# A change to a kernel

A Trainium2 kernel in Tile for eight cores. Each change is traced through the code before it is run; then its result is given, and at the end why.

## The reference

~~~python
import numpy as np
import jax
import jax.numpy as jnp
def _softmax(x, axis=-1):
    return jax.nn.softmax(x, axis=axis)
def _gelu(x):
    return jax.nn.gelu(x, approximate=True)
def _silu(x):
    return jax.nn.silu(x)
def _sigmoid(x):
    return jax.nn.sigmoid(x)
def _layernorm(x, axis=-1, eps=1e-05):
    m = jnp.mean(x, axis=axis, keepdims=True)
    v = jnp.var(x, axis=axis, keepdims=True)
    return (x - m) / jnp.sqrt(v + eps)
def _scatter_add(tgt, idx, src, axis=0):
    return tgt.at[idx].add(src)
def _segment_sum(src, seg, n):
    return jax.ops.segment_sum(src, seg, n)
kernel_name = 'mk_macaron_d1_jaxref_r4_0c7779'
def setup_float32(seed: int=0):
    np.random.seed(seed)
    _w = jnp.asarray
    def _L0_attn_setup():
        import math
        import jax, jax.numpy as jnp
        import numpy as np
        D_MODEL = 256
        N_HEADS = 16
        D_K = D_MODEL // N_HEADS
        D_C = 64
        B, S = (2, 512)
        key = jax.random.key(0)
        ks = jax.random.split(key, 7)
        sd = lambda fan_in: 1.0 / math.sqrt(fan_in)
        return {'x': jax.random.normal(ks[0], (B, S, D_MODEL), dtype=jnp.float32), 'W_dq': jax.random.uniform(ks[1], (D_MODEL, D_C), minval=-sd(D_MODEL), maxval=sd(D_MODEL), dtype=jnp.float32), 'W_uq': jax.random.uniform(ks[2], (D_C, N_HEADS * D_K), minval=-sd(D_C), maxval=sd(D_C), dtype=jnp.float32), 'W_dkv': jax.random.uniform(ks[3], (D_MODEL, D_C), minval=-sd(D_MODEL), maxval=sd(D_MODEL), dtype=jnp.float32), 'W_uk': jax.random.uniform(ks[4], (D_C, N_HEADS * D_K), minval=-sd(D_C), maxval=sd(D_C), dtype=jnp.float32), 'W_uv': jax.random.uniform(ks[5], (D_C, N_HEADS * D_K), minval=-sd(D_C), maxval=sd(D_C), dtype=jnp.float32), 'W_o': jax.random.uniform(ks[6], (N_HEADS * D_K, D_MODEL), minval=-sd(N_HEADS * D_K), maxval=sd(N_HEADS * D_K), dtype=jnp.float32)}
    _L0_attn_in = _L0_attn_setup()
    def _L0_ffn_setup():
        import jax, jax.numpy as jnp
        import numpy as np
        E = 8
        K = 2
        S = 1
        THRESHOLD = 0.7
        NORM_TOPK = True
        H = 256
        F = 256
        B, SEQ = (2, 256)
        key = jax.random.key(0)
        k1, k2, k3, k4, k5 = jax.random.split(key, 5)
        hidden_states = jax.random.normal(k1, (B, SEQ, H), jnp.float32)
        gate_weight = jax.random.normal(k2, (E, H), jnp.float32) * 0.02
        gate_up_proj = jax.random.normal(k3, (E, 2 * F, H), jnp.float32) * 0.02
        down_proj = jax.random.normal(k4, (E, H, F), jnp.float32) * 0.02
        sim = jax.random.uniform(k5, (E, E), jnp.float32)
        sim = (sim + sim.T) / 2.0
        sim = sim.at[jnp.arange(E), jnp.arange(E)].set(1.0)
        return {'hidden_states': hidden_states, 'gate_weight': gate_weight, 'gate_up_proj': gate_up_proj, 'down_proj': down_proj, 'similarity_matrix': sim}
    _L0_ffn_in = _L0_ffn_setup()
    _d = {'L0_attn_x': _L0_attn_in['x'], 'L0_attn_W_dq': _L0_attn_in['W_dq'], 'L0_attn_W_uq': _L0_attn_in['W_uq'], 'L0_attn_W_dkv': _L0_attn_in['W_dkv'], 'L0_attn_W_uk': _L0_attn_in['W_uk'], 'L0_attn_W_uv': _L0_attn_in['W_uv'], 'L0_attn_W_o': _L0_attn_in['W_o'], 'L0_ffn_gate_weight': _L0_ffn_in['gate_weight'], 'L0_ffn_gate_up_proj': _L0_ffn_in['gate_up_proj'], 'L0_ffn_down_proj': _L0_ffn_in['down_proj'], 'L0_ffn_similarity_matrix': _L0_ffn_in['similarity_matrix']}
    _x0 = _d['L0_attn_x']
    _d['L0_attn_x'] = jax.random.normal(jax.random.fold_in(jax.random.key(0), 1), (4, 1024, 256), dtype=_x0.dtype)
    del _x0
    return _d
def reference_float32(L0_attn_x, L0_attn_W_dq, L0_attn_W_uq, L0_attn_W_dkv, L0_attn_W_uk, L0_attn_W_uv, L0_attn_W_o, L0_ffn_gate_weight, L0_ffn_gate_up_proj, L0_ffn_down_proj, L0_ffn_similarity_matrix):
    def _L0_attn_ref(x, W_dq, W_uq, W_dkv, W_uk, W_uv, W_o):
        import math
        import jax, jax.numpy as jnp
        import numpy as np
        D_MODEL = 256
        N_HEADS = 16
        D_K = D_MODEL // N_HEADS
        D_C = 64
        B, S = (2, 512)
        Bx, Sx, _ = x.shape
        c_q = x @ W_dq
        Q = (c_q @ W_uq).reshape(Bx, Sx, N_HEADS, D_K)
        c_kv = x @ W_dkv
        K = (c_kv @ W_uk).reshape(Bx, Sx, N_HEADS, D_K)
        V = (c_kv @ W_uv).reshape(Bx, Sx, N_HEADS, D_K)
        scores = jnp.einsum('bqhd,bkhd->bhqk', Q, K) / math.sqrt(D_K)
        causal = jnp.tril(jnp.ones((Sx, Sx), dtype=bool))
        scores = jnp.where(causal, scores, -jnp.inf)
        attn = jax.nn.softmax(scores, axis=-1)
        out = jnp.einsum('bhqk,bkhd->bqhd', attn, V).reshape(Bx, Sx, N_HEADS * D_K)
        return out @ W_o
    def _L0_ffn_ref(hidden_states, gate_weight, gate_up_proj, down_proj, similarity_matrix):
        import jax, jax.numpy as jnp
        import numpy as np
        E = 8
        K = 2
        S = 1
        THRESHOLD = 0.7
        NORM_TOPK = True
        H = 256
        F = 256
        B, SEQ = (2, 256)
        b, s, h = hidden_states.shape
        x = hidden_states.reshape(-1, h)
        N = x.shape[0]
        logits = x @ gate_weight.T
        probs = jax.nn.softmax(logits.astype(jnp.float32), axis=-1)
        top_w, top_i = jax.lax.top_k(probs, K)
        if NORM_TOPK:
            top_w = top_w / jnp.clip(jnp.sum(top_w, -1, keepdims=True), 1e-12)
        primary_mask = jnp.zeros((E,), bool).at[top_i[:, :S].reshape(-1)].set(True)
        sim = jnp.where(primary_mask[None, :], similarity_matrix.astype(jnp.float32), -jnp.inf)
        best_j = jnp.argmax(sim, axis=-1)
        best_sim = jnp.max(sim, axis=-1)
        ids = jnp.arange(E)
        expert_map = jnp.where(~primary_mask & (best_sim >= THRESHOLD), best_j, ids)
        rerouted = expert_map[top_i]
        rows = jnp.arange(N)[:, None]
        dense = jnp.zeros((N, E), top_w.dtype).at[rows, rerouted].add(top_w)
        fw, fi = jax.lax.top_k(dense, K)
        combine = jnp.zeros((N, E), fw.dtype).at[rows, fi].add(jnp.where(fw > 0, fw, 0.0))
        gu = jnp.einsum('nh,efh->enf', x, gate_up_proj)
        g, u = jnp.split(gu, 2, axis=-1)
        hmid = jax.nn.silu(g) * u
        y = jnp.einsum('enf,ehf->enh', hmid, down_proj)
        out = jnp.einsum('ne,enh->nh', combine, y)
        return out.reshape(b, s, h)
    x = L0_attn_x
    x = x + 0.5 * _L0_ffn_ref(_layernorm(x, axis=-1), L0_ffn_gate_weight, L0_ffn_gate_up_proj, L0_ffn_down_proj, L0_ffn_similarity_matrix)
    x = x + _L0_attn_ref(_layernorm(x, axis=-1), L0_attn_W_dq, L0_attn_W_uq, L0_attn_W_dkv, L0_attn_W_uk, L0_attn_W_uv, L0_attn_W_o)
    x = x + 0.5 * _L0_ffn_ref(_layernorm(x, axis=-1), L0_ffn_gate_weight, L0_ffn_gate_up_proj, L0_ffn_down_proj, L0_ffn_similarity_matrix)
    return x
_drawn_inputs = setup_float32
def setup_float32(seed=0):
    import zlib
    import numpy as np
    out = dict(_drawn_inputs(seed))
    spreads = {}
    factors = {'L0_attn_W_dq': 8.0,
     'L0_attn_W_uq': 8.0,
     'L0_attn_W_dkv': 3.416,
     'L0_attn_W_uk': 8.0,
     'L0_attn_W_uv': 3.472,
     'L0_attn_W_o': 3.519,
     'L0_ffn_gate_weight': 5.39,
     'L0_ffn_gate_up_proj': 4.695,
     'L0_ffn_down_proj': 4.695}
    for name, (base, spread) in spreads.items():
        noise = np.random.default_rng([zlib.crc32(name.encode()), seed]).standard_normal(out[name].shape)
        drawn = base * np.exp(spread * noise) if base else spread * noise
        out[name] = jnp.asarray(drawn.astype(out[name].dtype))
    for name, factor in factors.items():
        out[name] = (out[name] * factor).astype(out[name].dtype)
    return out
def setup_inputs():
    return {k: jnp.asarray(v).astype(jnp.bfloat16) for k, v in setup_float32(0).items()}
def reference(**inputs):
    out = reference_float32(**{k: v.astype(jnp.float32) for k, v in inputs.items()})
    return jax.tree.map(lambda v: v.astype(jnp.bfloat16), out)
~~~

## The kernel

This version passes the check below.

~~~python
from collections import deque
import numpy as np
import concourse.bass as bass
from concourse import mybir
F16 = mybir.dt.float16
BF = mybir.dt.bfloat16
F32 = mybir.dt.float32
U32 = mybir.dt.uint32
ALU = mybir.AluOpType
ACT = mybir.ActivationFunctionType
AX = mybir.AxisListType
GROUPS = [list(range(8))]
BIG = 60000.0
def input_shard_spec():
    return {"L0_attn_x": (("core_a", "core_b"), None, None)}
class K:
    pass
def load_consts(k):
    nc, cp = k.nc, k.cp
    pid = nc.partition_id()
    k.par = pid % 2
    k.bat = pid // 2
    x = k.ins["L0_attn_x"]
    k.x = cp.tile([128, 4, 256], BF, name="x")
    xv = x[0].rearrange("(t i p) d -> p i t d", t=4, i=128, p=2)
    nc.sync.dma_start(out=k.x[:, 0:2], in_=xv[bass.ds(k.par, 1), :, 0:2].squeeze(0))
    nc.scalar.dma_start(out=k.x[:, 2:4], in_=xv[bass.ds(k.par, 1), :, 2:4].squeeze(0))
    cst = np.zeros((128, 521), np.float16)
    cst[:, 0:128] = np.eye(128)
    cst[:, 256:264] = np.arange(8)
    cst[16::32, 264] = 1.0
    for q in range(64):
        cst[q, 265 + q : 521 : 64] = 1.0
    cc = cp.tile([128, 521], F16, name="cst")
    nc.sync.dma_start(out=cc[:], in_=nc.inline_tensor(cst, name="c_cst")[:, :])
    k.id16 = cc[:, 0:128]
    k.sel = cc[:, 265:521]
    k.idb = cp.tile([128, 128], BF, name="idb")
    nc.vector.tensor_copy(k.idb[:], k.id16)
    k.mhalf = cp.tile([128, 4], F32, name="mhalf")
    nc.vector.memset(k.mhalf[:], -0.5)
    warm = cp.tile([128, 4], F32, name="warm")
    nc.scalar.activation(warm[:], k.mhalf[:], ACT.Silu)
    k.Vaug = cp.tile([128, 8, 16, 17], F16, name="Vaug")
    nc.vector.memset(k.Vaug[:, :, :, 16:17], 1.0)
    k.P = []
    for Tp in range(2):
        p = cp.tile([128, 2, 8, 4, 128], F16, name=f"P{Tp}")
        nc.vector.memset(p[:, :, 0, :, 0:64], 0.0)
        k.P.append(p)
    k.KT = cp.tile([128, 4, 4, 1024], F16, name="KT")
    k.L = []
    for Tp in range(2):
        q = cp.tile([128, 2, 128], F16, name=f"L{Tp}")
        nc.vector.memset(q[:], 0.0)
        k.L.append(q)
    k.Wuk = cp.tile([64, 16, 32], BF, name="Wukp")
    k.Wuq = cp.tile([128, 16, 32], BF, name="Wuqp")
    nc.vector.memset(k.Wuk[:], 0.0)
    nc.vector.memset(k.Wuq[:], 0.0)
    k.zero = cp.tile([128, 512], F16, name="zero")
    nc.vector.memset(k.zero[:], 0.0)
    g, d = k.ins["L0_ffn_gate_up_proj"], k.ins["L0_ffn_down_proj"]
    gw = cp.tile([8, 256], BF, name="gw")
    nc.scalar.dma_start(out=gw[:], in_=k.ins["L0_ffn_gate_weight"][:, :])
    k.wg, k.wdn = [], []
    for e in range(0, 8, 2):
        wn = k.wp.tile([128, 2, 4, 256], BF, tag="wng", name="wng", bufs=4)
        nc.sync.dma_start(out=wn[:], in_=g[e : e + 2].rearrange("e (t p) h -> p e t h", p=128))
        k.wg += [wn[:, 0], wn[:, 1]]
    for e in range(0, 8, 4):
        wn = k.wp.tile([128, 4, 2, 256], BF, name="wnd", bufs=2)
        nc.sync.dma_start(out=wn[:], in_=d[e : e + 4].rearrange("e (t p) f -> p e t f", p=128))
        k.wdn += [wn[:, i] for i in range(4)]
    k.sim = cp.tile([8, 8], BF, name="sim")
    nc.sync.dma_start(out=k.sim[:], in_=k.ins["L0_ffn_similarity_matrix"][:, :])
    k.gw = gw
    k.wgT = cp.tile([128, 8, 2, 512], BF, name="wgT")
    k.wdT = cp.tile([128, 8, 2, 256], BF, name="wdT")
    k.cc = cc
    k.id32 = cp.tile([8, 8], F32, name="id32")
    nc.vector.tensor_copy(k.id32[:], k.id16[0:8, 0:8])
    k.iota8 = cp.tile([128, 8], F32, name="iota8")
    nc.vector.tensor_copy(k.iota8[:], cc[:, 256:264])
    k.kbias = cp.tile([128, 1], F32, name="kbias")
    nc.vector.tensor_copy(k.kbias[:], cc[:, 264:265])
    k.ones = cp.tile([128, 16], F16, name="ones")
    nc.vector.memset(k.ones[:], 1.0)
def gate_T(k):
    nc, cp = k.nc, k.cp
    mean = cp.tile([8, 1], F32, name="gmean")
    nc.vector.tensor_reduce(mean[:], k.gw[:], axis=AX.X, op=ALU.add)
    nc.vector.tensor_scalar(mean[:], mean[:], 1.0 / 256, None, ALU.mult)
    gc = cp.tile([8, 256], F32, name="gc")
    nc.vector.tensor_scalar(gc[:], k.gw[:], mean[:], None, ALU.subtract)
    gh = cp.tile([8, 2, 256], F16, name="gh")
    nc.vector.tensor_copy(gh[:, 0], gc[:])
    nc.vector.tensor_tensor(gh[:, 1], gc[:], gh[:, 0], ALU.subtract)
    k.gT = cp.tile([128, 2, 2, 8], F16, name="gT")
    gp = k.sm.tile([128, 2, 2, 8], F16, tag="sm", name="gp")
    for i in range(2):
        for hk in range(2):
            nc.tensor.transpose(gp[:, i, hk], gh[:, i, 128 * hk : 128 * hk + 128], k.id16[0:8, 0:8])
    nc.vector.tensor_copy(k.gT[:], gp[:])
def attn_consts(k):
    nc, cp = k.nc, k.cp
    for T in range(4):
        for g in range(4):
            nc.gpsimd.memset(k.KT[:, T, g].bitcast(F32), 0.0)
    m = np.zeros((2, 128, 640), np.float16)
    q, kk = np.arange(64)[:, None], np.arange(128)[None, :]
    for p in range(2):
        one = np.where(2 * (kk % 64) + kk // 64 > 2 * q + p, -BIG, 0.0).astype(np.float16)
        m[p, 0:64, 256:384] = one
        m[p, 0:64, 384:512] = -BIG
        m[p, 64:128, 384:512] = one
        m[p, :, 512:640] = np.tile(one, (2, 1))
    mk = cp.tile([128, 640], F16, name="mask")
    mt = nc.inline_tensor(m, name="c_mask")
    nc.sync.dma_start(out=mk[:], in_=mt[bass.ds(k.par, 1), :, :].squeeze(0))
    k.mrow = mk[:, 0:512]
    k.maskq = mk[:, 512:640]
    k.Wd = cp.tile([128, 2, 128], BF, name="Wdc")
    nc.gpsimd.dma_start(out=k.Wd[:, :, 0:64], in_=k.ins["L0_attn_W_dkv"].rearrange("(t p) c -> p t c", p=128))
    nc.gpsimd.dma_start(out=k.Wd[:, :, 64:128], in_=k.ins["L0_attn_W_dq"].rearrange("(t p) c -> p t c", p=128))
    wuk = cp.tile([64, 256], BF, name="wuk")
    wuq = cp.tile([128, 256], BF, name="wuq")
    k.wuv = cp.tile([64, 256], BF, name="wuv")
    nc.sync.dma_start(out=wuk[:], in_=k.ins["L0_attn_W_uk"][:, :])
    nc.sync.dma_start(out=wuq[64:128, :], in_=k.ins["L0_attn_W_uq"][:, :])
    nc.sync.dma_start(out=k.wuv[:], in_=k.ins["L0_attn_W_uv"][:, :])
    k.wo = cp.tile([128, 2, 256], BF, name="wo")
    nc.sync.dma_start(out=k.wo[:], in_=k.ins["L0_attn_W_o"].rearrange("(t p) c -> p t c", p=128))
    nc.gpsimd.tensor_copy(k.Wuk[:, :, 0:16], wuk.rearrange("p (h d) -> p h d", d=16))
    nc.gpsimd.tensor_scalar(
        k.Wuq[64:128, :, 0:16], wuq[64:128, :].rearrange("p (h d) -> p h d", d=16), 0.25, 1.0, ALU.mult, ALU.mult
    )
def transpose_expert(k, e):
    nc = k.nc
    pg = k.mm.tile([128, 2, 512], BF, tag="mm", name="pg")
    for hk in range(2):
        for t in range(4):
            nc.tensor.transpose(pg[:, hk, 128 * t : 128 * t + 128], k.wg[e][:, t, 128 * hk : 128 * hk + 128], k.idb[:])
    if e % 2:
        nc.vector.tensor_copy(k.wgT[:, e], pg[:])
    else:
        nc.scalar.copy(k.wgT[:, e], pg[:])
def transpose_down(k, e):
    nc = k.nc
    pd = k.mm.tile([128, 2, 2, 256], BF, tag="mm", name="pd")
    for i in range(2):
        for fk in range(2):
            for t in range(2):
                nc.tensor.transpose(
                    pd[:, i, fk, 128 * t : 128 * t + 128], k.wdn[e + i][:, t, 128 * fk : 128 * fk + 128], k.idb[:]
                )
    nc.vector.tensor_copy(k.wdT[:, e : e + 2], pd[:])
class LN:
    def __init__(self, k, src, ts):
        nc, wp = k.nc, k.wp
        self.k = k
        mv = wp.tile([128, 2, 2], F32, name="mv", bufs=2)
        for i, t in enumerate(ts):
            st = wp.tile([128, 6], F32, name="st", bufs=2)
            nc.vector.bn_stats(st[:], src[:, t])
            nc.vector.bn_aggr(mv[:, i], st[:])
        rs = self.rs = wp.tile([128, 2], F32, name="rs", bufs=2)
        ve = wp.tile([128, 2], F32, name="ve", bufs=2)
        nc.vector.tensor_scalar(ve[:], mv[:, :, 1], 1e-5, None, ALU.add)
        self.pow = nc.gpsimd.tensor_tensor(rs[:], ve[:], k.mhalf[:, 0:2], ALU.pow)
        self.xh = wp.tile([128, 2, 256], F16, name="xh", bufs=2)
        for i, t in enumerate(ts):
            nc.vector.tensor_scalar(
                self.xh[:, i], src[:, t], mv[:, i, 0:1], rs[:, i : i + 1], ALU.subtract, ALU.mult
            )
    def high(self, copy=None):
        self.hi = transposed(self.k, self.xh, F16, "hT", copy)
        return self
def transposed(k, xh, dt, name, copy=None):
    nc = k.nc
    pt = k.sm.tile([128, 2, 256], dt, tag="sm", name="lnpt")
    xT = k.wp.tile([128, 2, 256], dt, name=name, bufs=2)
    for hk in range(2):
        for t in range(2):
            nc.tensor.transpose(
                pt[:, hk, 128 * t : 128 * t + 128],
                xh[:, t, 128 * hk : 128 * hk + 128],
                k.id16 if dt == F16 else k.idb[:],
            )
    (copy or nc.vector.tensor_copy)(xT[:], pt[:])
    return xT
class Route:
    def __init__(self, k, src, ts, c, W, oh):
        self.k, self.src, self.ts, self.c, self.W, self.oh = k, src, ts, c, W, oh
    def split(self):
        k, nc, wp = self.k, self.k.nc, self.k.wp
        if self.src.dtype == BF:
            return
        t0, t1 = self.ts
        assert t1 > t0
        pair = self.src[:, t0 : t1 + 1 : t1 - t0]
        self.hl = wp.tile([128, 2, 2, 256], F16, name="hl", bufs=1)
        nc.gpsimd.tensor_copy(self.hl[:, 0], pair)
        nc.gpsimd.tensor_tensor(self.hl[:, 1], pair, self.hl[:, 0], ALU.subtract)
    def turn(self, copy=None):
        k = self.k
        if self.src.dtype == BF:
            t0, t1 = self.ts
            self.xT = [transposed(k, self.src[:, t0 : t1 + 1 : t1 - t0], BF, "rT")]
        else:
            self.xT = [transposed(k, self.hl[:, i], F16, "rT", copy) for i in range(2)]
    def choose(self):
        k, nc, wp, c, oh = self.k, self.k.nc, self.k.wp, self.c, self.oh
        lg = k.sm.tile([128, 2, 8], F32, tag="sm", name="lg")
        terms = [(x, i) for x in self.xT for i in range(2)]
        for t in range(2):
            n = 0
            for xT, i in terms:
                for hk in range(2):
                    nc.tensor.matmul(
                        lg[:, t],
                        lhsT=xT[:, hk, 128 * t : 128 * t + 128],
                        rhs=k.gT[:, i, hk],
                        start=n == 0,
                        stop=n == 2 * len(terms) - 1,
                    )
                    n += 1
        ls = wp.tile([128, 2, 8], F32, name="ls", bufs=2)
        nc.vector.tensor_copy(ls[:], lg[:])
        mx = self.mx = wp.tile([128, 2, 8], F32, name="mx8", bufs=2)
        ix = wp.tile([128, 2, 8], U32, name="ix8", bufs=2)
        for t in range(2):
            nc.vector.max(mx[:, t], ls[:, t])
        for t in range(2):
            nc.vector.max_index(ix[:, t], mx[:, t], ls[:, t])
        ixf = self.ixf = wp.tile([128, 2, 2], F32, name="ixf", bufs=2)
        nc.vector.tensor_copy(ixf[:], ix[:, :, 0:2])
        self.io = k.iota8.unsqueeze(1).to_broadcast([128, 2, 8])
        nc.vector.tensor_tensor(
            oh[:, 2 * c : 2 * c + 2], self.io, ixf[:, :, 0:1].to_broadcast([128, 2, 8]), ALU.is_equal
        )
    def weigh(self, rs, WT):
        k, nc, wp, c = self.k, self.k.nc, self.k.wp, self.c
        df = wp.tile([128, 2], F32, name="df", bufs=2)
        nc.gpsimd.tensor_tensor(df[:], self.mx[:, :, 1], self.mx[:, :, 0], ALU.subtract)
        nc.gpsimd.tensor_tensor(df[:], df[:], rs[:], ALU.mult)
        th = wp.tile([128, 2], F32, name="rth", bufs=2)
        nc.scalar.activation(th[:], df[:], ACT.Tanh, scale=0.5)
        oh2 = wp.tile([128, 2, 8], F32, name="oh2", bufs=2)
        nc.vector.tensor_tensor(oh2[:], self.io, self.ixf[:, :, 1:2].to_broadcast([128, 2, 8]), ALU.is_equal)
        w12 = wp.tile([128, 2, 2], F32, name="w12", bufs=2)
        nc.gpsimd.tensor_scalar(w12[:, :, 0], th[:], -1.0, 1.0, ALU.mult, ALU.add)
        nc.gpsimd.tensor_scalar(w12[:, :, 1], th[:], 1.0, None, ALU.add)
        dn = wp.tile([128, 2], F32, name="dn", bufs=2)
        nc.gpsimd.tensor_tensor(dn[:], w12[:, :, 0], w12[:, :, 1], ALU.add)
        nc.gpsimd.tensor_scalar(dn[:], dn[:], 1e-12, None, ALU.max)
        nc.vector.reciprocal(dn[:], dn[:])
        nc.gpsimd.tensor_tensor(w12[:], w12[:], dn.unsqueeze(2).to_broadcast([128, 2, 2]), ALU.mult)
        nc.gpsimd.tensor_tensor(oh2[:], oh2[:], w12[:, :, 1:2].to_broadcast([128, 2, 8]), ALU.mult)
        wa = wp.tile([128, 2, 8], F32, name="wa", bufs=2)
        nc.gpsimd.tensor_tensor(
            wa[:], self.oh[:, 2 * c : 2 * c + 2], w12[:, :, 0:1].to_broadcast([128, 2, 8]), ALU.mult
        )
        nc.gpsimd.tensor_tensor(self.W[:, 2 * c : 2 * c + 2], wa[:], oh2[:], ALU.add)
        pw = k.sm.tile([8, 2, 128], F16, tag="sm", name="pw")
        for t in range(2):
            nc.tensor.transpose(pw[:, t], self.W[:, 2 * c + t], k.id16)
        nc.vector.tensor_copy(WT[:, 256 * c : 256 * c + 256], pw.rearrange("p t q -> p (t q)"))
def primary_exchange(k, oh, name):
    nc, wp = k.nc, k.wp
    pc = k.sm.tile([16, 4, 8], F32, tag="sm", name="pc")
    nc.tensor.matmul(pc[:], lhsT=k.ones[:], rhs=oh[:], start=True, stop=True)
    cnt = wp.tile([16, 8], F32, name=name + "cnt")
    nc.vector.tensor_reduce(cnt[:], pc.rearrange("p t e -> p e t"), axis=AX.X, op=ALU.add)
    allc = wp.tile([16, 8, 8], F32, name=name + "allc")
    with k.tc.collective(replica_groups=GROUPS, shared_outs=[allc[:]], sems=1) as cc:
        inc = cc.remote_dma_broadcast_einops(allc[:], cnt[:], remote_sem=cc.sems[0], repeat="R p f -> S p R f")
        cc.wait_inc(cc.sems[0], inc, acquire=[allc[:]])
    tot = wp.tile([8, 8], F32, name=name + "tot")
    nc.vector.tensor_reduce(tot[:], allc[0:8].rearrange("p r e -> p e r"), axis=AX.X, op=ALU.add)
    prim = wp.tile([8, 8], F32, name=name + "prim")
    nc.gpsimd.tensor_scalar(prim[:], tot[:], 0.5, None, ALU.is_gt)
    pen = wp.tile([8, 8], F32, name=name + "pen")
    nc.gpsimd.tensor_scalar(pen[:], prim[:], -1.0, 1e30, ALU.add, ALU.mult)
    sm = wp.tile([8, 8], F32, name=name + "sm")
    nc.gpsimd.tensor_tensor(sm[:], k.sim[:], prim[:], ALU.mult)
    nc.gpsimd.tensor_tensor(sm[:], sm[:], pen[:], ALU.add)
    bm = wp.tile([8, 8], F32, name=name + "bm")
    bi = wp.tile([8, 8], U32, name=name + "bi")
    nc.vector.max(bm[:], sm[:])
    nc.vector.max_index(bi[:], bm[:], sm[:])
    bj = wp.tile([8, 1], F32, name=name + "bj")
    nc.gpsimd.tensor_copy(bj[:], bi[:, 0:1])
    pself = wp.tile([8, 8], F32, name=name + "pself")
    nc.gpsimd.tensor_tensor(pself[:], prim[:], k.id32[:], ALU.mult)
    own = wp.tile([8, 1], F32, name=name + "own")
    nc.vector.tensor_reduce(own[:], pself[:], axis=AX.X, op=ALU.add)
    cond = wp.tile([8, 1], F32, name=name + "cond")
    nc.gpsimd.tensor_scalar(cond[:], bm[:, 0:1], 0.7, None, ALU.is_ge)
    nown = wp.tile([8, 1], F32, name=name + "nown")
    nc.gpsimd.tensor_scalar(nown[:], own[:], -1.0, -1.0, ALU.add, ALU.mult)
    nc.gpsimd.tensor_tensor(cond[:], cond[:], nown[:], ALU.mult)
    mj = wp.tile([8, 8], F32, name=name + "mj")
    nc.vector.scalar_tensor_tensor(mj[:], k.iota8[0:8, :], bj[:, 0:1], k.id32[:], ALU.is_equal, ALU.subtract)
    nc.vector.scalar_tensor_tensor(mj[:], mj[:], cond[:, 0:1], k.id32[:], ALU.mult, ALU.add)
    mb = wp.tile([8, 8], F16, name=name + "mb")
    nc.vector.tensor_scalar(mb[:], mj[:], 0.25, None, ALU.mult)
    return mb
def moe_gu(k, xT, hu, e, silu):
    nc, wp = k.nc, k.wp
    p = [k.mm.tile([128, 512], F32, tag="mm", name=n) for n in ("g", "u")]
    for s, off in ((0, 0), (1, 256)):
        for fh in range(2):
            for hk in range(2):
                nc.tensor.matmul(
                    p[s][:, 256 * fh : 256 * fh + 256],
                    lhsT=k.wgT[:, e, hk, off + 128 * fh : off + 128 * fh + 128],
                    rhs=xT[:, hk, :],
                    start=hk == 0,
                    stop=hk == 1,
                )
    ho = hu[:, e].rearrange("p a b -> p (a b)")
    if silu:
        sg = wp.tile([128, 512], F32, name="th", bufs=3)
        nc.scalar.activation(sg[:], p[0][:], ACT.Silu)
        nc.vector.scalar_tensor_tensor(ho, sg[:], 2.0, p[1][:], ALU.mult, ALU.mult)
        return
    th = wp.tile([128, 512], F32, name="th", bufs=3)
    nc.scalar.activation(th[:], p[0][:], ACT.Tanh, scale=0.5)
    hg = wp.tile([128, 512], F32, name="hg", bufs=2)
    nc.vector.scalar_tensor_tensor(hg[:], th[:], 1.0, p[0][:], ALU.add, ALU.mult)
    nc.vector.tensor_tensor(ho, hg[:], p[1][:], ALU.mult)
def moe_wb(k, mb, WT, c):
    nc, wp = k.nc, k.wp
    wb = wp.tile([128, 8, 256], F16, tag="wnd", name="wb", bufs=2)
    for q in range(4):
        pb = k.mm.tile([128, 2, 256], F32, tag="mm", name="pb")
        for i in range(2):
            nc.tensor.matmul(
                pb[:, i], lhsT=mb[:, 2 * q + i : 2 * q + i + 1].to_broadcast([8, 128]), rhs=WT[:, 256 * c : 256 * c + 256], start=True, stop=True
            )
        nc.scalar.copy(wb[:, 2 * q : 2 * q + 2], pb[:])
    return wb
def moe_hw(k, hu, wb, on_pool):
    nc, wp = k.nc, k.wp
    hw = [None] * 8
    for e in sorted(range(8), key=lambda e: e not in on_pool):
        hw[e] = wp.tile([128, 2, 256], F16, name=f"hw{e}", bufs=1)
        eng = nc.gpsimd if e in on_pool else nc.vector
        eng.tensor_tensor(hw[e][:], hu[:, e], wb[:, e].unsqueeze(1).to_broadcast([128, 2, 256]), ALU.mult)
    return hw
def moe_down(k, hw, i, out, res):
    nc = k.nc
    acc = k.sm.tile([128, 256], F32, tag="sm", name="acc")
    for e in range(8):
        for fk in range(2):
            nc.tensor.matmul(
                acc[:],
                lhsT=hw[e][:, fk, 128 * i : 128 * i + 128],
                rhs=k.wdT[:, e, fk, :],
                start=e == 0 and fk == 0,
                stop=e == 7 and fk == 1,
            )
    nc.vector.tensor_tensor(out, acc[:], res, ALU.add)
def project_c(k, ln, c, cT, copy):
    nc = k.nc
    pc = k.sm.tile([128, 256], F32, tag="sm", name="pcT")
    for hk in range(2):
        nc.tensor.matmul(pc[:], lhsT=k.Wd[:, hk], rhs=ln.hi[:, hk, :], start=hk == 0, stop=hk == 1)
    copy(cT[:, c], pc[:])
def exchange_c(k, cT, c, crecv):
    with k.tc.collective(replica_groups=GROUPS, shared_outs=[crecv[:]], sems=1) as cc:
        inc = cc.remote_dma_broadcast_einops(
            crecv[:], cT[0:64, c], remote_sem=cc.sems[0], repeat="R p f -> S p R f"
        )
        cc.wait_inc(cc.sems[0], inc, acquire=[crecv[:]])
def build_kv(k, crecv, c):
    nc, wp = k.nc, k.wp
    kvx = wp.tile([64, 4, 2, 64], F16, name="kvx", bufs=2)
    rv = crecv.rearrange("p (b r) f -> p b r f", r=2)[:, bass.ds(k.bat, 1)].squeeze(1)
    nc.gpsimd.tensor_copy(
        kvx.rearrange("p j r t -> p r j t"), rv.rearrange("p r (j t) -> p r j t", t=64)
    )
    kf = kvx.rearrange("p j r t -> p (j r t)")
    kn = wp.tile([128, 4, 512], F16, tag="wng", name="kn", bufs=4)
    for T in range(4):
        pk = k.mm.tile([128, 512], F32, tag="mm", name="pk")
        nc.tensor.matmul(
            pk[:], lhsT=k.Wuk[:, 4 * T : 4 * T + 4].rearrange("p h d -> p (h d)"), rhs=kf[:], start=True, stop=True
        )
        nc.scalar.activation(kn[:, T], pk[:], ACT.Identity, bias=k.kbias[:])
        if T == 1 and c == 0:
            for g in range(4):
                r = slice(32 * g, 32 * g + 32)
                nc.vector.tensor_copy(k.KT[r, 0:2, g, 0:512], kn[r, 0:2])
        elif T == 3:
            for g in range(4):
                r = slice(32 * g, 32 * g + 32)
                o = 0 if c else 2
                nc.sync.dma_start(out=k.KT[r, o:4, g, 512 * c : 512 * c + 512], in_=kn[r, o:4])
    for q in range(2):
        pv = k.mm.tile([128, 2, 256], F32, tag="mm", name="pv")
        for i in range(2):
            o = 256 * q + 128 * i
            nc.tensor.matmul(pv[:, i], lhsT=kf[:, o : o + 128], rhs=k.wuv[:], start=True, stop=True)
        i = 4 * c + 2 * q
        nc.scalar.copy(k.Vaug[:, i : i + 2, :, 0:16], pv.rearrange("p i (h d) -> p i h d", d=16))
def project_q(k, cT, J, Ts, stop):
    nc = k.nc
    c, o, n = J // 2, 128 * (J % 2), len(Ts)
    pq = k.mm.tile([128, n, 128], F32, tag="mm", name="pq")
    for x, T in enumerate(Ts):
        nc.tensor.matmul(
            pq[:, x],
            lhsT=k.Wuq[64:128, 4 * T : 4 * T + 4].rearrange("p h d -> p (h d)"),
            rhs=cT[64:128, c, o : o + 128],
            start=x == 0,
            stop=stop and x == n - 1,
            skip_group_check=True,
        )
    return pq
def queries(k, cT, J):
    pq = project_q(k, cT, J, range(4), True)
    Q = k.wp.tile([128, 4, 128], F16, name="Q1", bufs=2)
    k.nc.scalar.copy(Q[:], pq[:])
    return Q
def queries_max(k, cT, J, Tp):
    nc = k.nc
    pq = project_q(k, cT, J, (2 * Tp, 2 * Tp + 1), False)
    for x in range(2):
        nc.tensor.matmul(pq[:, x], lhsT=k.L[Tp][:, x], rhs=k.id16, start=False, stop=x == 1, skip_group_check=True)
    Q = k.wp.tile([128, 2, 128], F16, name="Q2", bufs=2)
    nc.scalar.copy(Q[:], pq[:])
    return Q
def row_max(k, Q, J, Tp):
    nc, wp = k.nc, k.wp
    n = (2 * J + 2) * 128
    for x in range(2):
        T = 2 * Tp + x
        for g in range(4):
            mt = wp.tile([128, 1], F32, name="mt", bufs=4)
            for s in range(0, n, 512):
                w = min(512, n - s)
                whole = s + w == n
                ps = k.mm.tile([128, 512], F32, tag="mm", name="p1")
                nc.tensor.matmul(ps[:, 0:w], lhsT=Q[:, T], rhs=k.KT[:, T, g, s : s + w], start=True, stop=True)
                junk = wp.tile([128, 512], F16, name="junk", bufs=2)
                nc.vector.tensor_tensor_reduce(
                    out=junk[:, 0:w],
                    in0=ps[:, 0:w],
                    in1=k.mrow[:, 512 - w : 512] if whole else k.zero[:, 0:w],
                    scale=-1.0,
                    scalar=mt[:] if s else 3.0e38,
                    op0=ALU.add,
                    op1=ALU.min,
                    accum_out=k.L[Tp][:, x, 32 * g + 16 : 32 * g + 17] if whole else mt[:],
                )
                yield
def scores_exp(k, Q2, J, Tp):
    nc = k.nc
    for x in range(2):
        for b in range(2 * J + 2):
            i = 2 * J + 1 - b
            lo = 64 if b == 0 else 0
            ps = k.mm.tile([128, 4, 128], F32, tag="mm", name="p2")
            for g in range(4):
                nc.tensor.matmul(
                    ps[:, g, lo:128],
                    lhsT=k.KT[:, 2 * Tp + x, g, 128 * i : 128 * i + 128],
                    rhs=Q2[:, x, lo:128],
                    start=g == 0,
                    stop=b > 1 and g == 3,
                    skip_group_check=True,
                )
            if b < 2:
                nc.tensor.matmul(
                    ps[:, :, lo : lo + 64],
                    lhsT=k.maskq,
                    rhs=k.sel.rearrange("p (g n) -> p g n", g=4),
                    start=False,
                    stop=True,
                    skip_group_check=True,
                )
            nc.scalar.activation(k.P[Tp][:, x, b, :, lo:128], ps[:, :, lo:128], ACT.Exp)
            yield
def attn_out(k, J, Tp, aT):
    nc, wp = k.nc, k.wp
    av = k.sm.tile([128, 8, 17], F32, tag="sm", name="av")
    for x in range(2):
        for g in range(4):
            for b in range(2 * J + 2):
                nc.tensor.matmul(
                    av[:, 4 * x + g],
                    lhsT=k.P[Tp][:, x, b, g],
                    rhs=k.Vaug[:, 2 * J + 1 - b, 8 * Tp + 4 * x + g],
                    start=(x == 0 and g == 0 and b == 0),
                    stop=b == 2 * J + 1,
                    skip_group_check=True,
                )
    rc = wp.tile([128, 8, 1], F32, name="rc", bufs=2)
    nc.vector.reciprocal(rc[:], av[:, :, 16:17])
    at = wp.tile([128, 8, 16], F16, name="at", bufs=2)
    nc.vector.tensor_tensor(at[:], av[:, :, 0:16], rc.to_broadcast([128, 8, 16]), ALU.mult)
    yield 0.6
    pt = k.sm.tile([128, 128], F16, tag="sm", name="atp")
    nc.tensor.transpose(pt[:], at.rearrange("p h d -> p (h d)"), k.id16)
    nc.scalar.copy(aT[:, Tp], pt[:])
    yield 0.6
    if Tp == 1:
        po = k.sm.tile([128, 256], F32, tag="sm", name="po")
        for kt in range(2):
            nc.tensor.matmul(po[:], lhsT=aT[:, kt], rhs=k.wo[:, kt], start=kt == 0, stop=kt == 1)
        nc.vector.tensor_tensor(k.x2[:, J], po[:], k.x1[:, J], ALU.add)
        yield 0.6
def attention(k, cT, before, after, fill, last):
    order = (0, 1, 3, 2)
    stages = [(J, Tp) for J in order for Tp in range(2)]
    ev = []
    def at(t, f):
        ev.append((t, len(ev), f))
    Q1, aT = {}, {}
    fifo = deque(fill)
    gens = {}
    def feed():
        try:
            return next(fifo[0])
        except StopIteration:
            fifo.popleft()
            return 0.0
    def adv(key):
        return lambda: next(gens[key])
    def start(J, Tp):
        if Tp == 0 and J in before:
            need, f = before[J]
            while need():
                feed()
            f()
        i = order.index(J)
        if i == 0 and Tp == 0:
            Q1[J] = queries(k, cT, J)
        if Tp == 1 and i + 1 < 4:
            if order[i + 1] in before:
                while before[order[i + 1]][0]():
                    feed()
            Q1[order[i + 1]] = queries(k, cT, order[i + 1])
        gens[("m", J, Tp)] = row_max(k, Q1[J], J, Tp)
    def start_exp(J, Tp):
        gens[("e", J, Tp)] = scores_exp(k, queries_max(k, cT, J, Tp), J, Tp)
    def out(J, Tp):
        if Tp == 0:
            aT[J] = k.wp.tile([128, 2, 128], F16, name="aT", bufs=2)
        g = attn_out(k, J, Tp, aT[J])
        next(g)
        fifo.append(g)
        if Tp == 1:
            fifo.extend(after.get(J, ()))
    t = 0.0
    ends = []
    for J, Tp in stages:
        at(t, lambda J=J, Tp=Tp: start(J, Tp))
        n = (2 * J + 2) * 128
        for _ in range(8):
            for s in range(0, n, 512):
                at(t + 0.001, adv(("m", J, Tp)))
                t += min(512, n - s) / 960 + 0.08
        ends.append(t)
    for s, (J, Tp) in enumerate(stages):
        t0 = ends[s]
        n = 4 * J + 4
        span = (ends[s + 1] - t0) if s + 1 < len(stages) else 0.0
        d = max(0.5, span / n)
        at(t0 + 0.5, lambda J=J, Tp=Tp: start_exp(J, Tp))
        for i in range(n):
            at(t0 + 1.2 + d * i, adv(("e", J, Tp)))
            if s + 1 == len(stages) and i % 3 == 2:
                at(t0 + 1.2 + d * i, lambda: next(last))
        at(t0 + 1.7 + d * n, lambda J=J, Tp=Tp: out(J, Tp))
    clock = 0.0
    for t, _, f in sorted(ev, key=lambda e: e[:2]):
        f()
        while fifo and clock <= t:
            clock = max(clock, t - 1.0) + feed()
    for g in fifo:
        for _ in g:
            pass
def store(k, ots, ts):
    nc, tc = k.nc, k.tc
    evs = [k.wp.tile([128, 8, 256], BF, tag="wng", name="ev", bufs=4) for _ in ts]
    with tc.collective(replica_groups=GROUPS, shared_outs=[ev[:] for ev in evs], sems=1) as cc:
        inc = 0
        for ev, ot in zip(evs, ots):
            inc += cc.remote_dma_broadcast_einops(ev[:], ot[:], remote_sem=cc.sems[0], repeat="R p f -> S p R f")
        cc.wait_inc(cc.sems[0], inc, acquire=[ev[:] for ev in evs])
    for ev, t in zip(evs, ts):
        eng = nc.sync if t % 2 == 0 else nc.scalar
        eng.dma_start(
            out=k.outs[0].rearrange("b (t i p) d -> t i b p d", t=4, i=128, p=2)[t],
            in_=ev.rearrange("i (b p) d -> i b p d", p=2),
        )
def kernel(tc, ins, outs):
    nc = tc.nc
    k = K()
    k.tc, k.nc, k.ins, k.outs = tc, nc, ins, outs
    PS = bass.MemoryType.PSUM
    with (
        tc.tile_pool(name="cp", bufs=1) as cp,
        tc.tile_pool(name="wp", bufs=1) as wp,
        tc.tile_pool(name="mmp", bufs=6, space=PS) as mm,
        tc.tile_pool(name="smp", bufs=2, space=PS) as sm,
    ):
        k.cp, k.wp, k.mm, k.sm = cp, wp, mm, sm
        load_consts(k)
        k.x1 = cp.tile([128, 4, 256], F32, name="x1")
        k.x2 = cp.tile([128, 4, 256], F32, name="x2")
        cT = cp.tile([128, 2, 256], F16, name="cT")
        hu = [cp.tile([128, 8, 2, 256], F16, name=f"hu{c}") for c in range(2)]
        def router(n):
            oh = wp.tile([128, 4, 8], F16, name="onehot" + n)
            W = wp.tile([128, 4, 8], F16, name="W" + n)
            WT = wp.tile([8, 512], F16, name="WT" + n)
            return oh, W, WT
        oh, W, WT = router("1")
        ln = [LN(k, k.x, (0, 1)).high()]
        gate_T(k)
        rt = [Route(k, k.x, (2 * c, 2 * c + 1), c, W, oh) for c in range(2)]
        for e in range(3):
            transpose_expert(k, e)
        for r in rt:
            r.turn()
        for r in rt:
            r.choose()
        mb = primary_exchange(k, oh, "m")
        ln.append(LN(k, k.x, (2, 3)).high())
        for e in range(8):
            if e in (1, 2):
                rt[e - 1].weigh(ln[e - 1].rs, WT)
            if e < 5:
                transpose_expert(k, e + 3)
            moe_gu(k, ln[0].hi, hu[0], e, True)
        for e in range(0, 8, 2):
            transpose_down(k, e)
        with tc.issue_after(ln[1].pow.ins):
            attn_consts(k)
        def mid_steps(c):
            wb = moe_wb(k, mb, WT, c)
            yield 1.5
            hw = moe_hw(k, hu[c], wb, (4, 5, 6, 7) if c else (7,))
            yield 1.0
            yield 1.0
            for i in range(2):
                moe_down(k, hw, i, k.x1[:, 2 * c + i], k.x[:, 2 * c + i])
                yield 1.2
            la = LN(k, k.x1, (2 * c, 2 * c + 1))
            yield 1.2
            yield 0.6
            la.high(nc.scalar.copy if c else None)
            yield 0.6
            project_c(k, la, c, cT, nc.scalar.copy if c else nc.vector.tensor_copy)
            crecv = cp.tile([64, 8, 256], F16, name=f"crecv{c}")
            exchange_c(k, cT, c, crecv)
            cr.append(crecv)
            yield 0.6
        cr = []
        for _ in mid_steps(0):
            pass
        for e in range(8):
            moe_gu(k, ln[1].hi, hu[1], e, True)
        build_kv(k, cr[0], 0)
        oh2, W2, WT2 = router("2")
        halves = [(0, 1), (2, 3)]
        ln2 = [None, None]
        def head2(c):
            copy = None if c else nc.scalar.copy
            r = Route(k, k.x2, halves[c], c, W2, oh2)
            l = ln2[c] = LN(k, k.x2, halves[c])
            r.split()
            yield 0.6
            yield 0.6
            l.high(copy)
            yield 0.6
            yield 0.6
            r.turn(copy)
            yield 0.6
            yield 0.6
            r.choose()
            yield 0.6
            yield 0.6
            yield 0.6
            yield 0.6
            r.weigh(l.rs, WT2)
            yield 0.6
        def gu_a(es, silu):
            for e in es:
                moe_gu(k, ln2[0].hi, hu[0], e, silu)
                yield 2.0
        attention(k, cT, {3: (lambda: len(cr) < 2, lambda: build_kv(k, cr[1], 1))}, {1: [head2(0)]}, [mid_steps(1)], gu_a(range(4), False))
        for _ in head2(1):
            pass
        mb = primary_exchange(k, oh2, "m")
        for _ in gu_a(range(4, 8), True):
            pass
        for e in range(8):
            moe_gu(k, ln2[1].hi, hu[1], e, True)
        for c in range(2):
            wb = moe_wb(k, mb, WT2, c)
            hw = moe_hw(k, hu[c], wb, (7,))
            ots = []
            for i, t in enumerate(halves[c]):
                ot = wp.tile([128, 256], BF, name="ot", bufs=4)
                moe_down(k, hw, i, ot[:], k.x2[:, t])
                ots.append(ot)
                if c:
                    store(k, [ot], [t])
            if c == 0:
                store(k, ots, halves[c])
~~~

## The check

Each version is built for the chip and then run in the instruction-level simulator with its race detector on. The run must end, and the outputs must be finite and agree with the reference within bounds. A version can fail by a data race, a semaphore race, a deadlock, NaN or inf, wrong values, a read of memory that it has not written, or a refusal by the build. The simulator fills memory that was never written with NaN and refuses most reads of bytes that still belong to an earlier tile. Tile gives a tile its slot at its first write; tiles of one tag take their slots in the order in which the code first writes them, while other ready work may be reordered; a deadlock over slots is found when the kernel is built.

## Change 1, to the kernel above

~~~diff
--- before.py
+++ after.py
@@ -29,12 +29,13 @@
     cst[:, 0:128] = np.eye(128)
     cst[:, 256:264] = np.arange(8)
     cst[16::32, 264] = 1.0
-    for q in range(64):
-        cst[q, 265 + q : 521 : 64] = 1.0
+    for s in range(2):
+        for r in range(32):
+            cst[r::32, 265 + 128 * s + 32 * s + r : 265 + 128 * s + 128 : 64] = 1.0
     cc = cp.tile([128, 521], F16, name="cst")
     nc.sync.dma_start(out=cc[:], in_=nc.inline_tensor(cst, name="c_cst")[:, :])
     k.id16 = cc[:, 0:128]
-    k.sel = cc[:, 265:521]
+    k.sel = cc[:, 265:521].rearrange("p (s n) -> p s n", s=2)
     k.idb = cp.tile([128, 128], BF, name="idb")
     nc.vector.tensor_copy(k.idb[:], k.id16)
     k.mhalf = cp.tile([128, 4], F32, name="mhalf")
@@ -43,17 +44,14 @@
     nc.scalar.activation(warm[:], k.mhalf[:], ACT.Silu)
     k.Vaug = cp.tile([128, 8, 16, 17], F16, name="Vaug")
     nc.vector.memset(k.Vaug[:, :, :, 16:17], 1.0)
+    k.KT = cp.tile([128, 4, 1024], F16, name="KT")
     k.P = []
-    for Tp in range(2):
-        p = cp.tile([128, 2, 8, 4, 128], F16, name=f"P{Tp}")
-        nc.vector.memset(p[:, :, 0, :, 0:64], 0.0)
+    for T in range(4):
+        p = cp.tile([128, 4, 1024], F16, name=f"P{T}")
+        nc.vector.memset(p[:, :, 0:64], 0.0)
         k.P.append(p)
-    k.KT = cp.tile([128, 4, 4, 1024], F16, name="KT")
-    k.L = []
-    for Tp in range(2):
-        q = cp.tile([128, 2, 128], F16, name=f"L{Tp}")
-        nc.vector.memset(q[:], 0.0)
-        k.L.append(q)
+    k.negmx = cp.tile([128, 2, 8, 128], F16, name="negmx")
+    nc.vector.memset(k.negmx[:], 0.0)
     k.Wuk = cp.tile([64, 16, 32], BF, name="Wukp")
     k.Wuq = cp.tile([128, 16, 32], BF, name="Wuqp")
     nc.vector.memset(k.Wuk[:], 0.0)
@@ -104,22 +102,18 @@
     nc.vector.tensor_copy(k.gT[:], gp[:])
 def attn_consts(k):
     nc, cp = k.nc, k.cp
-    for T in range(4):
-        for g in range(4):
-            nc.gpsimd.memset(k.KT[:, T, g].bitcast(F32), 0.0)
-    m = np.zeros((2, 128, 640), np.float16)
+    m = np.zeros((2, 128, 768), np.float16)
     q, kk = np.arange(64)[:, None], np.arange(128)[None, :]
     for p in range(2):
         one = np.where(2 * (kk % 64) + kk // 64 > 2 * q + p, -BIG, 0.0).astype(np.float16)
-        m[p, 0:64, 256:384] = one
-        m[p, 0:64, 384:512] = -BIG
-        m[p, 64:128, 384:512] = one
-        m[p, :, 512:640] = np.tile(one, (2, 1))
-    mk = cp.tile([128, 640], F16, name="mask")
+        m[p, :, 384:512] = np.tile(one, (2, 1))
+        for s in range(2):
+            m[p, :, 512 + 128 * s : 640 + 128 * s] = np.tile(one[32 * s : 32 * s + 32], (4, 1))
+    mk = cp.tile([128, 768], F16, name="mask")
     mt = nc.inline_tensor(m, name="c_mask")
     nc.sync.dma_start(out=mk[:], in_=mt[bass.ds(k.par, 1), :, :].squeeze(0))
     k.mrow = mk[:, 0:512]
-    k.maskq = mk[:, 512:640]
+    k.maskr = mk[:, 512:768].rearrange("p (s n) -> p s n", s=2)
     k.Wd = cp.tile([128, 2, 128], BF, name="Wdc")
     nc.gpsimd.dma_start(out=k.Wd[:, :, 0:64], in_=k.ins["L0_attn_W_dkv"].rearrange("(t p) c -> p t c", p=128))
     nc.gpsimd.dma_start(out=k.Wd[:, :, 64:128], in_=k.ins["L0_attn_W_dq"].rearrange("(t p) c -> p t c", p=128))
@@ -382,22 +376,12 @@
         kvx.rearrange("p j r t -> p r j t"), rv.rearrange("p r (j t) -> p r j t", t=64)
     )
     kf = kvx.rearrange("p j r t -> p (j r t)")
-    kn = wp.tile([128, 4, 512], F16, tag="wng", name="kn", bufs=4)
     for T in range(4):
         pk = k.mm.tile([128, 512], F32, tag="mm", name="pk")
         nc.tensor.matmul(
             pk[:], lhsT=k.Wuk[:, 4 * T : 4 * T + 4].rearrange("p h d -> p (h d)"), rhs=kf[:], start=True, stop=True
         )
-        nc.scalar.activation(kn[:, T], pk[:], ACT.Identity, bias=k.kbias[:])
-        if T == 1 and c == 0:
-            for g in range(4):
-                r = slice(32 * g, 32 * g + 32)
-                nc.vector.tensor_copy(k.KT[r, 0:2, g, 0:512], kn[r, 0:2])
-        elif T == 3:
-            for g in range(4):
-                r = slice(32 * g, 32 * g + 32)
-                o = 0 if c else 2
-                nc.sync.dma_start(out=k.KT[r, o:4, g, 512 * c : 512 * c + 512], in_=kn[r, o:4])
+        nc.scalar.activation(k.KT[:, T, 512 * c : 512 * c + 512], pk[:], ACT.Identity, bias=k.kbias[:])
     for q in range(2):
         pv = k.mm.tile([128, 2, 256], F32, tag="mm", name="pv")
         for i in range(2):
@@ -428,61 +412,94 @@
     nc = k.nc
     pq = project_q(k, cT, J, (2 * Tp, 2 * Tp + 1), False)
     for x in range(2):
-        nc.tensor.matmul(pq[:, x], lhsT=k.L[Tp][:, x], rhs=k.id16, start=False, stop=x == 1, skip_group_check=True)
+        for jj in range(2):
+            nc.tensor.matmul(
+                pq[:, x, 64 * jj : 64 * jj + 64],
+                lhsT=k.negmx[:, Tp, 2 * J + jj, :],
+                rhs=k.id16[:, 64 * x : 64 * x + 64],
+                start=False,
+                stop=x == 1 and jj == 1,
+                skip_group_check=True,
+            )
     Q = k.wp.tile([128, 2, 128], F16, name="Q2", bufs=2)
     nc.scalar.copy(Q[:], pq[:])
     return Q
-def row_max(k, Q, J, Tp):
+def row_max(k, Q1, J, Tp):
     nc, wp = k.nc, k.wp
-    n = (2 * J + 2) * 128
-    for x in range(2):
-        T = 2 * Tp + x
-        for g in range(4):
-            mt = wp.tile([128, 1], F32, name="mt", bufs=4)
-            for s in range(0, n, 512):
-                w = min(512, n - s)
-                whole = s + w == n
-                ps = k.mm.tile([128, 512], F32, tag="mm", name="p1")
-                nc.tensor.matmul(ps[:, 0:w], lhsT=Q[:, T], rhs=k.KT[:, T, g, s : s + w], start=True, stop=True)
-                junk = wp.tile([128, 512], F16, name="junk", bufs=2)
-                nc.vector.tensor_tensor_reduce(
-                    out=junk[:, 0:w],
-                    in0=ps[:, 0:w],
-                    in1=k.mrow[:, 512 - w : 512] if whole else k.zero[:, 0:w],
-                    scale=-1.0,
-                    scalar=mt[:] if s else 3.0e38,
-                    op0=ALU.add,
-                    op1=ALU.min,
-                    accum_out=k.L[Tp][:, x, 32 * g + 16 : 32 * g + 17] if whole else mt[:],
-                )
+    for jj in range(2):
+        j = 2 * J + jj
+        n = (j + 1) * 128
+        chunks = [(s, min(512, n - s)) for s in range(0, n, 512)]
+        mt = wp.tile([128, 4], F32, name="mt", bufs=2)
+        for s, w in chunks:
+            for gp in range(2):
+                ps = [k.mm.tile([128, 512], F32, tag="mm", name="p1") for _ in range(2)]
+                for i in range(2):
+                    g = 2 * gp + i
+                    for th in range(2):
+                        T = 2 * Tp + th
+                        nc.tensor.matmul(
+                            ps[i][64 * th : 64 * th + 64, 0:w],
+                            lhsT=Q1[32 * g : 32 * g + 32, T, 64 * jj : 64 * jj + 64],
+                            rhs=k.KT[32 * g : 32 * g + 32, T, s : s + w],
+                            start=True,
+                            stop=True,
+                            skip_group_check=True,
+                        )
+                for i in range(2):
+                    g = 2 * gp + i
+                    whole = s + w == n
+                    junk = wp.tile([128, 512], F16, name="junk", bufs=2)
+                    nc.vector.tensor_tensor_reduce(
+                        out=junk[:, 0:w],
+                        in0=ps[i][:, 0:w],
+                        in1=k.mrow[:, 512 - w : 512] if whole else k.zero[:, 0:w],
+                        scale=-1.0,
+                        scalar=mt[:, g : g + 1] if s else 3.0e38,
+                        op0=ALU.add,
+                        op1=ALU.min,
+                        accum_out=k.negmx[:, Tp, j, 32 * g + 16 : 32 * g + 17] if whole else mt[:, g : g + 1],
+                    )
                 yield
-def scores_exp(k, Q2, J, Tp):
+def scores_exp(k, Q2, J, T, x):
     nc = k.nc
-    for x in range(2):
-        for b in range(2 * J + 2):
-            i = 2 * J + 1 - b
-            lo = 64 if b == 0 else 0
-            ps = k.mm.tile([128, 4, 128], F32, tag="mm", name="p2")
-            for g in range(4):
-                nc.tensor.matmul(
-                    ps[:, g, lo:128],
-                    lhsT=k.KT[:, 2 * Tp + x, g, 128 * i : 128 * i + 128],
-                    rhs=Q2[:, x, lo:128],
-                    start=g == 0,
-                    stop=b > 1 and g == 3,
-                    skip_group_check=True,
-                )
-            if b < 2:
-                nc.tensor.matmul(
-                    ps[:, :, lo : lo + 64],
-                    lhsT=k.maskq,
-                    rhs=k.sel.rearrange("p (g n) -> p g n", g=4),
-                    start=False,
-                    stop=True,
-                    skip_group_check=True,
-                )
-            nc.scalar.activation(k.P[Tp][:, x, b, :, lo:128], ps[:, :, lo:128], ACT.Exp)
+    segs = [(2 * J + 1, 64, 64)] + [(i, 0, 128) for i in range(2 * J, -1, -1)]
+    dst = 64
+    for si, ss in enumerate([segs[0:4], segs[4:8]]):
+        if not ss:
+            continue
+        w = sum(s[2] for s in ss)
+        for gp in range(2):
+            ps = [k.mm.tile([128, 512], F32, tag="mm", name="p2") for _ in range(2)]
+            col = 0
+            for i, q0, n in ss:
+                for y in range(2):
+                    g = 2 * gp + y
+                    nc.tensor.matmul(
+                        ps[y][:, col : col + n],
+                        lhsT=k.KT[32 * g : 32 * g + 32, T, 128 * i : 128 * i + 128],
+                        rhs=Q2[32 * g : 32 * g + 32, x, q0 : q0 + n],
+                        start=col == 0,
+                        stop=True,
+                        skip_group_check=True,
+                    )
+                col += n
+            if si == 0:
+                for hf in range(2):
+                    for y in range(2):
+                        r = slice(64 * gp + 32 * y, 64 * gp + 32 * y + 32)
+                        nc.tensor.matmul(
+                            ps[y][:, 0:128],
+                            lhsT=k.maskr[r, hf],
+                            rhs=k.sel[r, hf],
+                            start=False,
+                            stop=True,
+                            skip_group_check=True,
+                        )
+            for y in range(2):
+                nc.scalar.activation(k.P[T][:, 2 * gp + y, dst : dst + w], ps[y][:, 0:w], ACT.Exp)
             yield
+        dst += w
 def attn_out(k, J, Tp, aT):
     nc, wp = k.nc, k.wp
     av = k.sm.tile([128, 8, 17], F32, tag="sm", name="av")
@@ -491,7 +508,7 @@
             for b in range(2 * J + 2):
                 nc.tensor.matmul(
                     av[:, 4 * x + g],
-                    lhsT=k.P[Tp][:, x, b, g],
+                    lhsT=k.P[2 * Tp + x][:, g, 128 * b : 128 * b + 128],
                     rhs=k.Vaug[:, 2 * J + 1 - b, 8 * Tp + 4 * x + g],
                     start=(x == 0 and g == 0 and b == 0),
                     stop=b == 2 * J + 1,
@@ -545,7 +562,8 @@
             Q1[order[i + 1]] = queries(k, cT, order[i + 1])
         gens[("m", J, Tp)] = row_max(k, Q1[J], J, Tp)
     def start_exp(J, Tp):
-        gens[("e", J, Tp)] = scores_exp(k, queries_max(k, cT, J, Tp), J, Tp)
+        Q2 = queries_max(k, cT, J, Tp)
+        gens[("e", J, Tp)] = (u for x in range(2) for u in scores_exp(k, Q2, J, 2 * Tp + x, x))
     def out(J, Tp):
         if Tp == 0:
             aT[J] = k.wp.tile([128, 2, 128], F16, name="aT", bufs=2)
@@ -558,18 +576,18 @@
     ends = []
     for J, Tp in stages:
         at(t, lambda J=J, Tp=Tp: start(J, Tp))
-        n = (2 * J + 2) * 128
-        for _ in range(8):
+        for n in ((2 * J + 1) * 128, (2 * J + 2) * 128):
             for s in range(0, n, 512):
-                at(t + 0.001, adv(("m", J, Tp)))
-                t += min(512, n - s) / 960 + 0.08
+                for gp in range(2):
+                    at(t + 0.001, adv(("m", J, Tp)))
+                    t += 2 * (min(512, n - s) / 1200 + 0.18)
         ends.append(t)
     for s, (J, Tp) in enumerate(stages):
         t0 = ends[s]
-        n = 4 * J + 4
+        n = 4 if J < 2 else 8
         span = (ends[s + 1] - t0) if s + 1 < len(stages) else 0.0
-        d = max(0.5, span / n)
-        at(t0 + 0.5, lambda J=J, Tp=Tp: start_exp(J, Tp))
+        d = max(0.6, span / n)
+        at(t0 + 0.4, lambda J=J, Tp=Tp: start_exp(J, Tp))
         for i in range(n):
             at(t0 + 1.2 + d * i, adv(("e", J, Tp)))
             if s + 1 == len(stages) and i % 3 == 2:
~~~

### Trace

1. The hunks in order.
 - `cst`: columns 265:521 are filled by `s`, `r`, and `k.sel` becomes a [128, 2, 128] view.
 - Tiles: `k.KT` shrinks to [128, 4, 1024]; `k.P` becomes four [128, 4, 1024] tiles; `k.L` gives way to `k.negmx` [128, 2, 8, 128].
 - `attn_consts`: the `KT` memsets go; the mask tile is 768 wide, with `k.maskr` replacing `k.maskq`.
 - `build_kv`: `kn` (tag `wng`) and the `KT` copies and DMAs go; the activation writes `KT`.
 - `queries_max`: four K=128 matmuls from `negmx`.
 - `row_max` and `scores_exp`: pairs of `mm` banks, 32-row operands.
 - `attn_out`: new `P` index. `start_exp`: chains two generators.
 - `attention`: new event counts, with `n = 4 if J < 2 else 8`.

2. Is the selector right? For s=1, r=31 the start is 265+128+63 and the end 265+256, step 64, giving local columns 63 and 127. For s=0, r=0 the columns are 0 and 64. So row r of every 32-row group selects queries 32s+r in both halves. `maskr[s]` holds `one[32s:32s+32]` tiled four times. Summed over `hf`, the product is `one[n % 64, key]`. The two agree. The operand starts at byte 530, a multiple of two.

3. Is every byte of `KT` written before a read? `k.KT[:, T, 512 * c : 512 * c + 512]` is written for T=0..3 on all 128 partitions. J=0 and 1 read at most 512 keys, which c=0 wrote. J=3 and then 2 need c=1, and `before[3]` runs `build_kv(k, cr[1], 1)` first, before the next `queries`. Rows 32g+16 get bias 1.0 from `kbias`, and rows 17..31 of each group are zero from padded `Wuk`. The memset is no longer needed.

4. `row_max`, J=0: jj=0 gives n=128, one chunk, two `gp` trips; jj=1 gives n=256. The mask slice `512 - w : 512` ends with `one` in columns 384:512, so the last 128 keys are masked, which is block j for the 64 queries of that j. J=3, jj=1: n=1024, chunks (0,512) and (512,512); the first writes `mt[:, g]`, the second reads it and writes `negmx[:, Tp, 7, 32g+16]`. The middle case J=2, jj=0 has n=640: chunks 512 and 128, and the latter uses `mrow[:, 384:512]`. All sound.

5. Do different row tiles share a bank? The Trainium skill's PSUM page says that two TensorE writes from different row tiles of one tiling mode into one bank × quadrant collide. In `row_max`, `ps[i]` receives only g=2gp+i, both `th` writes coming from rows 32g and landing on partitions 0:64 and 64:128. In `scores_exp`, `ps[y]` gets rows 32(2gp+y); the mask slice starts at 64gp+32y, the same number. Each bank therefore has one row tile. Start partitions 0, 32, 64 and 96 are legal tile positions.

6. Accumulation bits in `scores_exp`: `start=col == 0` clears the bank once; later segments write disjoint columns with clear bits, so they overwrite. The mask adds over 0:128, already written by segments 0 (0:64) and 1 (64:192). Columns 64:128 are block 2J with queries 0:64, the diagonal for those. Right.
 In `row_max`, the two `start=True` writes lie in different quadrants, so neither clears the other.

7. `queries_max`: `negmx[:, Tp, 2J+jj, :]` times identity columns 64x:64x+64 moves partition 64x+q to query column 64jj+q, row 32g+16. Partition half x holds T=2Tp+x. The add goes onto bits that `project_q` set. Unwritten columns of `negmx` hold the memset zero.

8. `P` layout, J=3: the segments are 64 + 3·128 = 448 into columns 64:512, then 4·128 = 512 into 512:1024. J=2: second group is two segments, 256 wide. J=0: 192 into 64:256. Block b sits at 128b, as `attn_out` reads it; columns 0:64 stay zero.

9. Space and slots: `P` is 4·8192 bytes as before, `KT` falls from 32 KiB to 8 KiB, `negmx` takes 4 KiB against 1 KiB. The `wng` tag keeps its 4096-byte size for `wn` and `ev`. No generator holds an `mm` tile over a `yield`, and the pairs need two of six banks.

10. Do event counts meet the generators? `row_max` yields 2 per chunk, and the schedule loops over both n values, every chunk and two `gp`: J=2 gives 2·(2+2)=8 on each side. `scores_exp` yields 2 for J<2 and 4 for J≥2 per T, doubled over x: 4 and 8. No `StopIteration` leaks.

11. What else hangs on `n`? In the same loop stands `if s + 1 == len(stages) and i % 3 == 2:` with `next(last)`. `order` ends in 2, so the last stage is J=2, Tp=1. Before, n was 4·2+4=12, so i = 2, 5, 8, 11: four calls. Now n=8, so i = 2, 5: two calls.
 `last` is `gu_a(range(4), False)`, which runs one `moe_gu` per `next`. Call one does e=0, call two e=1. Experts 2 and 3 remain in the suspended generator.

12. Does anything drain `last` later? The tail of `attention` is `for g in fifo:`, and `last` is never appended to `fifo`. `kernel` keeps no other handle on it. Afterwards come `gu_a(range(4, 8), True)` for experts 4..7 and a full loop into `hu[1]`. So no second-layer write reaches `hu[0][:, 2]` and `hu[0][:, 3]`.

13. What do those bytes hold? `hu[0]` is one `cp` tile, filled for all eight experts in the first FFN by `moe_gu(k, ln[0].hi, hu[0], e, True)`. The final `moe_hw(k, hu[c], wb, (7,))` reads all of it, so experts 2 and 3 contribute the first layer's hidden values. The memory was written, belongs to the same tile and is ordered, so neither NaN nor a stale-tile refusal arises.

14. Is the error large enough? Half the tokens of each core are affected wherever experts 2 or 3 carry weight, about a quarter of the routing in the mean. Gate and down weights are scaled by 4.695, so an expert's output is of order one, and the input changed by half an FFN plus attention. Those entries differ by a good part of an expert output.

15. Weighing: the tiling, masks, maxima and layout trace correctly, and no race or slot cycle shows. The certain fault on every schedule is the two missing `next(last)` calls, which leaves stale but finite activations for experts 2 and 3. The forecast is wrong values at the output comparison.

Verdict before the run: it gives wrong values (chance of passing: 4 in 100).

### Result

The version gave wrong values.

~~~text
AssertionError: relative error 4.871422e-02 > 2e-2
assert 0.04871421575321004 < 0.02
~~~

## Trying a fix

Step 11 found it: with `n` at 8, `i % 3 == 2` calls `next(last)` twice. The relative error 4.871422e-02 against 2e-2 fits stale experts 2 and 3 in `hu[0]`. A repair must supply four calls; `i % 2 == 1` keeps them inside the last stage.

~~~diff
--- before.py
+++ after.py
@@ -591,5 +591,5 @@
         for i in range(n):
             at(t0 + 1.2 + d * i, adv(("e", J, Tp)))
-            if s + 1 == len(stages) and i % 3 == 2:
+            if s + 1 == len(stages) and i % 2 == 1:
                 at(t0 + 1.2 + d * i, lambda: next(last))
         at(t0 + 1.7 + d * n, lambda J=J, Tp=Tp: out(J, Tp))
~~~

At i = 1, 3, 5 and 7 the generator runs experts 0 to 3, so all of `hu[0]` is rewritten before `moe_hw`. Four calls meet four yields, so no StopIteration arises. The first call comes at i = 1, long after `head2(0)` has set `ln2[0].hi`. Each `moe_gu` takes two of six `mm` banks and holds none over a yield. A smaller numerical fault hidden by the stale values is the remaining risk. Chance of passing: 93 in 100.

The patched version passed the check.

The pass confirms that the two missing calls were the whole fault that this check could see; the feared smaller numerical error did not show. It does not show how near the bound the output now lies, and the patched version was not run on a chip. The patch cures the fault, adds no order and gives up no part of the change. By the code, a drain of `last` after the loop over `fifo` would also serve; it was not run.

## Why change 1 failed

A generator emits only as much as it is advanced, and what is left in it when the trace of the program ends is simply absent; the rule comes from the code. Before the change, 12 events gave i = 2, 5, 8, 11, exactly the four calls that the four experts need. No line tied the two counts together. A chip would be harmed too, since the instructions are absent from the program (not run).

The trace in hindsight. Steps 11 to 13 decided it, and they hold: the call count, the missing drain and the finite stale bytes.

Step 9's numbers hold: for `negmx`, 2·8·128 F16 elements are 4096 bytes, and the two `L` tiles held 2·2·128·2 = 1024; the `P` and `KT` figures recount as well. In step 14 "Gate" must be read as `L0_ffn_gate_up_proj`, whose factor is 4.695; that of `L0_ffn_gate_weight` is 5.39.

Step 14's "about a quarter of the routing" was an estimate; the message settles that the error exceeds the bound. The patched version keeps the tiling, mask, `negmx` and `P` layout unchanged and passed, so the check raised nothing against what steps 2 to 10 describe; the chip is not run.

To carry over. When a change alters how many events a schedule emits, recount every other generator advanced by the same loop index, and check whether anything drains what is left of it.
